# A change to a kernel

A Trainium2 kernel in raw Bass. Each change is traced through the code before it is run; then its result is given, and at the end why.

## The inputs

The reference program's inputs, by name, type and shape:

~~~text
x: float32 [8, 256, 256]
cond_1024: float32 [8, 256]
ctx_1024: float32 [8, 77, 256]
mask_BxS2_bf1: bool [8, 77]
mask_SxS_bk0: bool [256, 256]
L0_xcond_adaLN_W: float32 [256, 2304]
L0_xcond_adaLN_b: float32 [2304]
L0_xcond_norm1_w: float32 [256]
L0_xcond_qkv_W: float32 [256, 768]
L0_xcond_attn_out_W: float32 [256, 256]
L0_xcond_normc_w: float32 [256]
L0_xcond_cq_W: float32 [256, 256]
L0_xcond_ck_W: float32 [256, 256]
L0_xcond_cv_W: float32 [256, 256]
L0_xcond_co_W: float32 [256, 256]
L0_xcond_norm2_w: float32 [256]
L0_xcond_mlp_W1: float32 [256, 1024]
L0_xcond_mlp_b1: float32 [1024]
L0_xcond_mlp_W2: float32 [1024, 256]
L0_xcond_mlp_b2: float32 [256]
L1_xcond_w_ada: float32 [256, 2304]
L1_xcond_b_ada: float32 [2304]
L1_xcond_w_qkv: float32 [256, 768]
L1_xcond_b_qkv: float32 [768]
L1_xcond_w_so: float32 [256, 256]
L1_xcond_b_so: float32 [256]
L1_xcond_w_q: float32 [256, 256]
L1_xcond_b_q: float32 [256]
L1_xcond_w_kv: float32 [256, 512]
L1_xcond_b_kv: float32 [512]
L1_xcond_w_co: float32 [256, 256]
L1_xcond_b_co: float32 [256]
L1_xcond_w_m1: float32 [256, 2048]
L1_xcond_b_m1: float32 [2048]
L1_xcond_w_m2: float32 [1024, 256]
L1_xcond_b_m2: float32 [256]
L2_xcond_W_mod: float32 [256, 1536]
L2_xcond_b_mod: float32 [1536]
L2_xcond_W_qkv: float32 [256, 768]
L2_xcond_b_qkv: float32 [768]
L2_xcond_W_proj: float32 [256, 256]
L2_xcond_b_proj: float32 [256]
L2_xcond_W_qc: float32 [256, 256]
L2_xcond_b_qc: float32 [256]
L2_xcond_W_kvc: float32 [256, 512]
L2_xcond_b_kvc: float32 [512]
L2_xcond_W_cproj: float32 [256, 256]
L2_xcond_b_cproj: float32 [256]
L2_xcond_W_mlp1: float32 [256, 1024]
L2_xcond_b_mlp1: float32 [1024]
L2_xcond_W_mlp2: float32 [1024, 256]
L2_xcond_b_mlp2: float32 [256]
L3_xcond_ln_gamma: float32 [256]
L3_xcond_ln_beta: float32 [256]
L3_xcond_Wq: float32 [256, 256]
L3_xcond_Wk: float32 [256, 256]
L3_xcond_Wv: float32 [256, 256]
L3_xcond_router_W: float32 [768, 3]
L3_xcond_router_b: float32 [3]
L3_xcond_e_w1: float32 [3, 768, 512]
L3_xcond_e_b1: float32 [3, 512]
L3_xcond_e_w2: float32 [3, 512, 256]
L3_xcond_e_b2: float32 [3, 256]
L3_xcond_gate_w1: float32 [768, 256]
L3_xcond_gate_b1: float32 [256]
L3_xcond_gate_w2: float32 [256, 256]
L3_xcond_gate_b2: float32 [256]
L3_xcond_out_w: float32 [256, 256]
L3_xcond_out_b: float32 [256]
~~~

## The kernel

This version passes the check below. Parts that the changes do not touch are left out, as marked.

~~~python
from contextlib import ExitStack
import concourse.bass as bass
from concourse import mybir
ALU = mybir.AluOpType
ACT = mybir.ActivationFunctionType
F32 = mybir.dt.float32
U8 = mybir.dt.uint8
I32 = mybir.dt.int32
AX_X = mybir.AxisListType.X
P = 128
B, S, D = 8, 256, 256
SC = 77
SCP = 96
H, HD = 16, 16
CT = D // P
QT = S // P
HPT = P // HD
PAIR = 2
# ... lines 19 to 21 left out
E_N, RH = 3, 512
# ... lines 23 to 25 left out
SCALE = HD ** -0.5
# ... lines 27 to 30 left out
SELF = {0: (2, 2), 1: (4, 1), 2: (2, 2)}
# ... lines 32 to 34 left out
class Mark:
    def __init__(self, sem, per):
        self.sem, self.per, self.credit = sem, per, max(per)
    def base(self, l):
        return self.credit + TURNS * sum(self.per[:l])
    def of(self, l, i, k):
        return i * self.per[l] + (self.base(l) + k)
# ... lines 42 to 48 stand in the diff
    return [a, 2 * a, 2 * a + c, 2 * a + 2 * c]
def between(l):
# ... lines 51 to 59 stand in the diff
    m = [f"M{x}" for x in range(HT_N if l == 1 else HT_N // 2)]
    first = [(x, 0) for x in m]
    if l == 1:
        first[5:5] = [("T2", 1)]
    else:
        first[4:4] = [("T2", 1)]
    first[1:1] = [("OC", 1)]
    return first + [("MO", 0)] + [(x, 1) for x in m] + [("MO", 1)]
def projection_uses(l):
    both = lambda *names: [(n, j, o) for j in range(PAIR) for n, o in names]
    if l < 3:
        uses = both(("T0", "A"))
        uses += both(("K", "A" if l == 0 else "V"), ("Q", "A"), ("V0", "V"))
        owner = {"VC": "A", "O": "V", "T1": "A", "QC": "A", "OC": "V", "T2": "A", "MO": "V"}
        rest = [x for step in sorted(between(l)) for x in between(l)[step]] + tail(l)
        uses += [(n, j, owner.get(n, "V" if l == 1 else "A")) for n, j in rest]
    else:
        uses = both(("T0", "A"), ("VC", "A"))
        uses += both(("Q", "A")) + both(("S", "A")) + both(("PT", "A"))
        uses += both(("EV", "A")) + both(("RL", "A")) + both(("RT", "V"))
        uses += both(*[(f"M{m}", "A") for m in range(M3 // 2)])
        uses += both(*[(f"E{e}", "V") for e in range(E_N)])
        uses += both(("GO", "V")) + both(("RR", "A")) + both(("OUT", "V"))
    return uses
NSELF = [PAIR * groups(SELF[l][0]) for l in range(3)]
NCROSS = PAIR * groups(CROSS[0])
NG = [n + NCROSS for n in NSELF] + [0]
USES = [projection_uses(l) for l in range(4)]
INDEX = [{(n, j): k for k, (n, j, _) in enumerate(u)} for u in USES]
# ... lines 89 to 94 stand in the diff
           ("L1_xcond_b_qkv", 6), ("L1_xcond_b_q", 2), ("L1_xcond_b_kv", 4), ("L1_xcond_b_m1", 16),
           ("L2_xcond_b_qkv", 6), ("L2_xcond_b_qc", 2), ("L2_xcond_b_kvc", 4), ("L2_xcond_b_mlp1", 8),
           ("L3_xcond_ln_gamma", 2), ("L3_xcond_ln_beta", 2), ("L3_xcond_e_b1", 12), ("L3_xcond_gate_b1", 2)]
ROW, NROW = {}, 0
# ... lines 99 to 106 left out
KEY_BANKS = CT * ((B * SC + 511) // 512)
# ... lines 108 to 111 left out
def mod_rows(KM, l):
    n = (0, 9 * D, 18 * D, 24 * D)
    return KM[0:B].rearrange("p j c h s -> p (j c h s)")[:, n[l]:n[l + 1]]
def padded(VP, j, t, n):
    return VP[0:n, j, t].rearrange("p h e (u d) -> p h (e u) d", d=HD)[:, :, 0:4:3, :]
# ... lines 117 to 121 left out
def build(nc, a, out):
    A = lambda l, n: a[f"L{l}_xcond_{n}"]
    with ExitStack() as ctx:
        def sb(name, shape, dt=F32):
            return ctx.enter_context(nc.sbuf_tensor(name, shape, dt))
        def sem(name):
            return ctx.enter_context(nc.semaphore(name))
# ... lines 129 to 131 left out
        KM = sb("KM", [P, PAIR, CT, HPT, S])
# ... lines 133 to 138 left out
        kT = sb("kT", [P, PAIR, CT, S])
# ... lines 140 to 144 left out
        kcT = sb("kcT", [P, CT, B * SC])
# ... lines 146 to 153 left out
        maskS = sb("maskS", [P, QT, S])
        maskC = sb("maskC", [P, B, SC])
        maskCj = sb("maskCj", [P, PAIR, SC])
        maskSw = sb("maskSw", [P, QT * S // 4], I32)
        maskCw = sb("maskCw", [P, B * SC // 4], I32)
# ... lines 159 to 167 left out
        left1 = maskS[:, :, :].rearrange("p t k -> p (t k)")[:, 0:4 * SC].rearrange("p (h k) -> p h k", h=4)
        left2 = maskC[:, :, :].rearrange("p (n h) k -> p n h k", n=2)
        rden = sb("rden", [P, CT * S])
        sums = sb("sums", [P, PAIR, QT, H])
        rsum = sb("rsum", [P, QT, H])
        stats = sb("stats", [P, PAIR, QT, 6])
# ... lines 174 to 179 stand in the diff
        ranchor = sb("ranchor", [E_N, B + 1])
        ranc = sb("ranc", [E_N, PAIR])
        rb = sb("rb", [E_N, 1])
# ... lines 183 to 186 left out
        scratch = nc.dram_tensor("gate_rows", [3, B, 3 * D], F32, kind="Internal").ap()
        bank = [ctx.enter_context(nc.psum_tensor(f"bank{n}", [P, 512], F32)) for n in range(8)]
        pj, ps, pt, po, pn = bank[0:2], bank[2:4], bank[4:6], bank[6], bank[7]
# ... lines 190 to 195 stand in the diff
        s_phase = sem("engine_done_with_layer")
        s_pre_full = sem("prelude_bank_full")
        s_pre_empty = sem("prelude_bank_emptied_by_scalar")
        s_rows = sem("modulation_rows_bank_emptied_by_vector")
        s_pre_dve = sem("prelude_vector_step")
        s_pre_act = sem("prelude_scalar_step")
# ... lines 202 to 213 stand in the diff
        var_ready = mark("variance_ready", [2 * n for n in NLN])
        rstd_ready = mark("rstd_ready", [2 * n for n in NLN])
        xh_ready = mark("tokens_normalised", [2 * n for n in NLN])
        rope_ready = mark("rope_done", [4, 0, 0, 0])
        scored = mark("scores_ready", NG)
        maxed = mark("max_ready", NG)
        exped = mark("exp_ready", NG)
        chosen = mark("topk_applied", [0, NCROSS, 0, 0])
        turned = mark("probs_transposed", NG)
        copied = [mark(f"probsT_copied_{n}", [sum(by_vector(l, g) == (n == "vector") for g in range(NG[l])) for l in range(4)]) for n in ("scalar", "vector")]
        sums_turned = mark("denominators_transposed", [4, 4, 4, 0])
        sums_copied = mark("denominators_copied", [4, 4, 4, 0])
        spread = mark("denominators_spread", [4, 4, 4, 0])
        summed = mark("values_summed", NG)
        normed = mark("heads_normalised", [4, 4, 4, 0])
# ... lines 229 to 235 stand in the diff
        dve_own = mark("vector_own_step", DVE_LINKS)
        def region(buf, at, *shape):
            n = 1
# ... lines 239 to 243 left out
            elif len(shape) == 3:
# ... lines 245 to 261 left out
        W3 = lay(w_even, [("out", CT, D), ("e1a", E_N, CT, RH), ("g1a", CT, D), ("r", 4, E_N), ("ra", CT, E_N)])
# ... lines 263 to 266 left out
        kp = lambda w: w.rearrange("(k p) n -> p k n", p=P)
        LOADS = [
            [("qkv", "qkv_W"), ("so", "attn_out_W"), ("cq", "cq_W"), ("ck", "ck_W"), ("cv", "cv_W"), ("co", "co_W"), ("m1", "mlp_W1"), ("m2", "mlp_W2")],
# ... lines 270 to 276 stand in the diff
        VC = lambda l, name: ROW[f"L{l}_xcond_{name}"]
        BK = {1: VC(1, "b_qkv") + 2, 2: VC(2, "b_qkv") + 2}
        BV = {(1, 0): VC(1, "b_qkv") + 4, (2, 0): VC(2, "b_qkv") + 4, (1, 1): VC(1, "b_kv") + 2, (2, 1): VC(2, "b_kvc") + 2}
        BKC = {1: VC(1, "b_kv"), 2: VC(2, "b_kvc")}
        B1 = {0: VC(0, "mlp_b1"), 1: VC(1, "b_m1"), 2: VC(2, "b_mlp1")}
        MOD = {0: [(0, 1, 2), (3, 4, 5), (6, 7, 8)], 1: [(0, 1, 2), (3, 4, 5), (6, 7, 8)], 2: [(0, 1, 2), None, (3, 4, 5)]}
        def wait_full(eng, l, i, name, j):
            eng.wait_ge(full.sem, full.of(l, i, INDEX[l][name, j] + 1))
        def wait_taken(eng, l, i, name, j):
            k = INDEX[l][name, j]
            m = emptied[USES[l][k][2]]
            eng.wait_ge(m.sem, m.of(l, i, ORDER[l][k]))
        def wait_free(eng, l, i, name, j, *needs):
# ... lines 290 to 292 left out
            least = {owner: ORDER[l][last] - (0 if k >= 2 else emptied[owner].per[l])}
# ... lines 294 to 297 left out
            for owner, k_ in least.items():
                eng.wait_ge(emptied[owner].sem, emptied[owner].of(l, i, k_))
# ... lines 300 to 302 left out
        def wait_group(eng, m, l, i, n, start=0):
            if n >= start:
                eng.wait_ge(m.sem, m.of(l, i, n - start + 1))
            else:
                eng.wait_ge(m.sem, m.before(l, i, m.per[l] + n - start + 1))
        def wait_copied(eng, l, i, n):
            g = n % NG[l]
            m = copied[by_vector(l, g)]
# ... lines 311 to 317 stand in the diff
            g, per = n - NSELF[l] * cross, H // hg
            return cross, g // (QT * per), g // per % QT, g % per * hg, hg, kts, SCP if cross else kts * P, SCP if cross else P
        def layer_done(eng, l):
            eng.drain().then_inc(s_phase, 1)
            eng.wait_ge(s_phase, 5 * (l + 1))
        def hidden(j, l):
            if l == 3:
# ... lines 325 to 330 stand in the diff
            sp.dma_start(crow, a["cond_1024"]).then_inc(s_in, 16)
            ctx_tok = stage[0:SC, 0:B * D].rearrange("p (b d) -> p b d", b=B)
            sp.dma_start(ctx_tok, a["ctx_1024"].rearrange("b s d -> s b d")).then_inc(s_in, 16)
# ... lines 334 to 340 left out
            for l, n in enumerate(("adaLN_b", "b_ada", "b_mod")):
                sp.dma_start(mod_rows(KM, l), A(l, n).rearrange("(o n) -> o n", o=1).to_broadcast([B, ADA_N[l]])).then_inc(s_in, 16)
            for l, n in enumerate(("adaLN_W", "w_ada", "W_mod")):
                sp.dma_start(WA[str(l)], kp(A(l, n))).then_inc(s_ada[l], 16)
                if l == 0:
                    sp.dma_start(X[:, :, :, :].rearrange("p b t d -> p (b t) d"), a["x"].rearrange("b (t p) d -> p (b t) d", p=P)).then_inc(s_in, 16)
                    sp.dma_start(maskSw[:, :].rearrange("p (t k) -> p t k", t=QT), a["mask_SxS_bk0"].rearrange("(t p k) -> p t k", p=P, t=QT)).then_inc(s_in, 16)
                    sp.dma_start(maskCw[:, :], a["mask_BxS2_bf1"].rearrange("(o k) -> o k", o=1).to_broadcast([P, B * SC // 4])).then_inc(s_in, 16)
                    sp.dma_start(cosT[:, :], a["rope_cos"]).then_inc(s_in, 16)
                    sp.dma_start(sinT[:, :], a["rope_sin"]).then_inc(s_in, 16)
                    sp.dma_start(rb[:, :], A(3, "router_b").rearrange("(e o) -> e o", o=1)).then_inc(s_in, 16)
            for name, src in LOADS[0]:
                sp.dma_start(W[0][name], kp(A(0, src))).then_inc(s_w[0], 16)
            for l in range(3):
                sp.wait_ge(s_rows, ROWS_IN[l])
                for n, m in enumerate(MOD[l]):
                    g = (m or MOD[l][0])[2]
                    sp.dma_start(scratch[l, :, n * D:(n + 1) * D], mod_rows(KM, l)[:, g * D:(g + 1) * D]).then_inc(s_gates_out, 16)
# ... lines 359 to 361 left out
            for l in range(4):
                r = 0
                for n in BROWS[l]:
                    v = A(l, n)
# ... lines 366 to 368 left out
                    else:
                        sp.dma_start(brow[:, r, :], v.rearrange("(o n) -> o n", o=1).to_broadcast([P, D])).then_inc(s_brow, 16)
# ... lines 371 to 381 stand in the diff
                    sp.dma_start(W[3]["g1"], kp(A(3, "gate_w1")[0:4 * P, :])).then_inc(s_w[3], 16)
                    for e in range(E_N):
                        sp.dma_start(W[3]["e1"][:, e], kp(A(3, "e_w1")[e, 0:4 * P, :])).then_inc(s_w[3], 16)
                        sp.dma_start(W[3]["e2"][:, e], kp(A(3, "e_w2")[e])).then_inc(s_w[3], 16)
                else:
                    for name, src in LOADS[l + 1]:
                        sp.dma_start(W[l + 1][name], kp(A(l + 1, src))).then_inc(s_w[l + 1], 16)
                if l == 3:
                    with sp.Fori(0, TURNS) as i:
                        for j in range(PAIR):
                            sp.wait_ge(added.sem, added.of(3, i, j + 1))
                            sp.dma_start(out[bass.ds(i * PAIR + j, 1)].rearrange("o (t p) d -> p (o t) d", p=P),
                                         X[:, bass.ds(i * PAIR + j, 1)].rearrange("p o t d -> p (o t) d")).then_inc(s_out, 16)
                    sp.wait_ge(s_out, 16 * B)
                else:
                    sp.wait_ge(s_pre_empty, KEYS_IN[l])
                    with sp.Fori(0, TURNS) as i:
                        for j in range(PAIR):
# ... lines 400 to 421 stand in the diff
            pool.wait_ge(s_pre_pool, 1)
            nc.gpsimd.affine_select(out=ident[:, :], in_=ident[:, :], compare_op=ALU.not_equal, fill=1.0,
# ... lines 424 to 432 stand in the diff
            pool.wait_ge(s_gates_out, 16 * 9)
            for j in range(PAIR):
                nc.gpsimd.memset(KM[:, j].rearrange("p c h s -> p (c h s)"), 0.0).then_inc(s_const, 1)
            pool.drain().then_inc(s_phase, 1)
            pool.wait_ge(s_phase, 5)
            def inverse(l, i, k):
                pool.wait_ge(var_ready.sem, var_ready.of(l, i, k + 1))
                nc.gpsimd.tensor_tensor(rstd[:, k % 2, :], ve[:, k % 2, :], mhalf[:, 0:QT], ALU.pow).then_inc(rstd_ready.sem, 1)
            def pick(l, i, j):
                b = i * PAIR + j
                if l < 3:
                    last = emptied["A"]
                    k = INDEX[l]["T2", j]
                    pool.wait_ge(last.sem, last.before(l, i, ORDER[l][k]))
                    if l == 0:
                        nc.gpsimd.tensor_copy(maskCj[:, j, :], maskC[:, bass.ds(b, 1), :].rearrange("p o k -> p (o k)"))
                    nc.gpsimd.tensor_copy(cols[:, j, :], mods[:, l, :, bass.ds(b, 1)].rearrange("p c o -> p (c o)"))
                else:
                    pool.wait_ge(added.sem, added.before(l, i, j + 1))
                    nc.gpsimd.tensor_copy(anc[:, j, :], anchor[:, :, bass.ds(b, 1)].rearrange("p c o -> p (c o)"))
                    nc.gpsimd.tensor_copy(ranc[:, j:j + 1], ranchor[:, bass.ds(b, 1)])
                    nc.gpsimd.tensor_copy(kT[:, j, :, 0:SC], kcT[:, :, bass.ds(b * SC, SC)])
                src = ctxnT if l == 2 else ctxT
                nc.gpsimd.tensor_copy(cs[:, j, :, 0:SC], src[:, :, bass.ds(b * SC, SC)]).then_inc(picked.sem, 1)
# ... lines 457 to 463 stand in the diff
                        inverse(l, i + 1, k)
            for l in range(4):
# ... lines 466 to 472 left out
                turn(l, TURNS - 1, False)
                if l < 3:
# ... lines 475 to 480 stand in the diff
                uses[0] += 1
                if 1 <= u - 2 <= ROWS_IN[2]:
                    pe.wait_ge(s_rows, u - 2)
                elif u >= 2:
# ... lines 485 to 507 left out
            for l in range(3):
                pe.wait_ge(s_rows, ROWS_IN[l])
                b_ = pre_bank()
                rows = mod_rows(KM, l)
# ... lines 512 to 533 left out
            def context_keys(l):
                src = ctxnT if l == 2 else ctxT
                for c in range(CT):
                    for n in range(0, B * SC, 512):
                        w = min(512, B * SC - n)
                        b_ = pre_bank()
                        mm(b_[:, 0:w], [(W[l]["ck"][:, k, c * P:(c + 1) * P], src[:, k, n:n + w]) for k in range(CT)]).then_inc(s_pre_full, 1)
            def to_channels(l, i, j, n):
                pe.wait_ge(xh_ready.sem, xh_ready.of(l, i, 2 * n + j + 1))
# ... lines 543 to 560 left out
            def use(l, i, name, j):
# ... lines 562 to 564 left out
                if name == "VC":
                    pe.wait_ge(picked.sem, picked.of(l, i, j + 1))
                    b_ = wait_free(pe, l, i, "VC", j)
                    mm(b_[0:SCP, 0:D], [(cs[:, j, k, :], w["cv"][:, k, :]) for k in range(CT)]).then_inc(full.sem, 1)
                elif name in ("O", "OC"):
                    cross = name == "OC"
                    pe.wait_ge(normed.sem, normed.of(l, i, 2 * cross + j + 1))
                    tokens_out(l, i, name, j, w["co" if cross else "so"], 0, o)
                elif name in ("T1", "T2"):
                    to_channels(l, i, j, int(name[1]))
                elif name == "QC":
                    channels_out(l, i, "QC", j, w["cq"], 0, x, "T1")
                elif name == "MO":
# ... lines 578 to 580 left out
                elif l == 1:
                    m = int(name[1:])
                    b_ = wait_free(pe, l, i, name, j, "T2")
                    for half in range(2):
                        at = half * HID + m * P
                        last = mm(b_[:, half * S:(half + 1) * S], [(w["m1"][:, k, at:at + P], x(k)) for k in range(CT)])
                    last.then_inc(full.sem, 1)
                else:
                    channels_out(l, i, name, j, w["m1"], 2 * int(name[1:]) * P, x, "T2")
            def attentions(l, i):
                e = ends(l)
                for step in range(NG[l] + SUM_LAG):
                    if step < NG[l]:
                        n = step
                        cross, j, qt, h0, hg, kts, width, kp_ = parts(l, n)
                        if n in (0, *e):
                            if l == 0 and not cross:
# ... lines 598 to 604 stand in the diff
                            keys = KM[:, j, h // HPT, h % HPT, 0:SCP] if cross else (
                                KM[:, j, h // HPT, h % HPT, qt * P:(qt + 1) * P] if kts == 1 else KM[:, j, h // HPT, h % HPT, :])
                            last = nc.tensor.matmul(ps[n % 2][:, x * width:(x + 1) * width], qT[:, j, h // HPT, qt * P:(qt + 1) * P], keys, start=True, stop=True)
                        last.then_inc(scored.sem, 1)
                    if 0 <= step - 2 < NG[l]:
                        n = step - 2
                        cross, j, qt, h0, hg, kts, width, kp_ = parts(l, n)
                        if l == 1 and cross:
                            pe.wait_ge(chosen.sem, chosen.of(l, i, n - NSELF[l] + 1))
# ... lines 614 to 616 left out
                        for x in range(hg):
                            for k in range(kts):
                                at = (x * kts + k) * P
                                keys_ = SC if cross else P
                                last = nc.tensor.transpose(pt[n % 2][0:keys_, at:at + P], probs[:, n % 4, x * width + k * P:x * width + k * P + keys_], ident[:, :])
                        last.then_inc(turned.sem, 1)
                    if step - 2 in e:
                        k = e.index(step - 2)
                        pe.wait_ge(spread.sem, spread.of(l, i, k + 1))
                        for t in range(QT):
                            for c in range(CT):
                                last = nc.tensor.transpose(pn[:, c * S + t * P:c * S + (t + 1) * P], rden[:, t * D + c * P:t * D + (c + 1) * P], ident[:, :])
                        last.then_inc(sums_turned.sem, 1)
                    if 0 <= step - SUM_LAG < NG[l]:
                        n = step - SUM_LAG
                        cross, j, qt, h0, hg, kts, width, kp_ = parts(l, n)
                        if n in (0, *e):
                            k = 2 * cross + j
                            if k:
                                pe.wait_ge(normed.sem, normed.of(l, i, k))
                            else:
                                pe.wait_ge(normed.sem, normed.before(l, i, 4))
                            wait_taken(pe, l, i, "VC" if cross else "V0", j)
                        wait_copied(pe, l, i, n)
                        for x in range(0, hg, 2):
# ... lines 642 to 644 left out
                            for u in range(2):
                                for k in range(kts):
                                    kt = qt if (kts == 1 and not cross) else k
# ... lines 648 to 653 left out
            for l in range(3):
                w = W[l]
                pe.wait_ge(s_w[l], LOADED[l])
                context_keys(l)
                pe.wait_ge(s_pre_empty, KEYS_IN[l])
                with pe.Fori(0, TURNS) as i:
                    for j in range(PAIR):
                        to_channels(l, i, j, 0)
                    for j in range(PAIR):
                        x = lambda k: hT[:, j, k, :]
                        channels_out(l, i, "K", j, w["qkv"], D, x, "T0")
# ... lines 665 to 667 left out
                    for name, j in tail(l):
                        use(l, i, name, j)
                layer_done(pe, l + 1)
# ... lines 671 to 676 stand in the diff
                    lhs = W3["e1a"][:, m // 4, k, m % 4 * P:(m % 4 + 1) * P] if m < 4 * E_N else W3["g1a"][:, k, (m - 4 * E_N) * P:(m - 4 * E_N + 1) * P]
                    last = nc.tensor.matmul(b_[:, m * B:(m + 1) * B], lhs, cT[:, k, :], start=(k == 0), stop=(k == CT - 1))
            mm(b_[0:E_N, M3 * B:(M3 + 1) * B], [(W3["ra"][:, k, :], cT[:, k, :]) for k in range(CT)]).then_inc(s_pre_full, 1)
            pe.wait_ge(s_pre_empty, KEYS_IN[3] + 1)
            with pe.Fori(0, TURNS) as i:
                for j in range(PAIR):
                    to_channels(l, i, j, 0)
                    pe.wait_ge(picked.sem, picked.of(l, i, j + 1))
                    b_ = wait_free(pe, l, i, "VC", j)
# ... lines 686 to 688 left out
                for j in range(PAIR):
                    b_ = wait_free(pe, l, i, "S", j, "Q")
                    for t in range(QT):
                        last = mm(b_[:, t * SC:(t + 1) * SC], [(qT[:, j, k, t * P:(t + 1) * P], kT[:, j, k, 0:SC]) for k in range(CT)])
                    last.then_inc(full.sem, 1)
                for j in range(PAIR):
                    pe.wait_ge(dve3.sem, dve3.of(l, i, 3 + j))
                    b_ = wait_free(pe, l, i, "PT", j)
                    for t in range(QT):
                        last = nc.tensor.transpose(b_[0:SC, t * P:(t + 1) * P], probs[:, j, t * SC:(t + 1) * SC], ident[:, :])
                    last.then_inc(full.sem, 1)
                for j in range(PAIR):
                    b_ = wait_free(pe, l, i, "EV", j, "PT", "VC")
# ... lines 702 to 705 left out
                for j in range(PAIR):
                    b_ = wait_free(pe, l, i, "RL", j, "EV")
                    mm(b_[0:E_N, 0:S], [(W3["r"][:, k, :], comb(j)(k)) for k in range(4)]).then_inc(full.sem, 1)
# ... lines 709 to 734 left out
        def _(act):
# ... lines 736 to 752 left out
            for l in range(3):
                b_ = pre_bank()
                at = 0
                for n, m in enumerate(MOD[l]):
                    if m is None:
                        continue
                    for what in range(2):
                        o = mods[:, l, 4 * n + 2 * what:4 * n + 2 * what + 2, :]
                        src = b_[:, at:at + CT * B].rearrange("p (c b) -> p c b", c=CT)
# ... lines 762 to 791 left out
            def channels(l, i, j, n):
# ... lines 793 to 806 left out
                last.then_inc(emptied["A"].sem, 1)
            def queries(l, i, j, cross):
# ... lines 809 to 818 left out
                last.then_inc(emptied["A"].sem, 1)
            def use(l, i, name, j):
# ... lines 821 to 826 left out
                elif name[0] == "M" and name != "MO":
# ... lines 828 to 830 left out
                    if l == 1:
                        nc.scalar.activation(hid[:, m, :], b_[:, 0:S], ACT.Silu, bias=vec[:, B1[l] + m:B1[l] + m + 1]).then_inc(silu_done.sem, 1)
                    else:
# ... lines 834 to 836 left out
                        last.then_inc(emptied["A"].sem, 1)
            def attentions(l, i):
                e = ends(l)
                for step in range(NG[l] + SUM_LAG):
# ... lines 841 to 846 left out
                    if step < NG[l]:
                        n = step
                        cross, j, qt, h0, hg, kts, width, kp_ = parts(l, n)
# ... lines 850 to 857 left out
                    if step - 2 in e:
                        k = e.index(step - 2) + 1
                        act.wait_ge(sums_turned.sem, sums_turned.of(l, i, k))
# ... lines 861 to 863 left out
            def values(l, i, j):
                wait_full(act, l, i, "VC", j)
                b_ = bank_of(l, "VC", j)
                if l == 3:
                    last = copy_(V3(VP, j), b_[0:SCP, 0:D])
                else:
                    last = copy_(padded(VP, j, 0, SCP), b_[0:SCP, 0:D].rearrange("p (h e d) -> p h e d", e=2, d=HD))
                last.then_inc(emptied["A"].sem, 1)
            for l in range(3):
                context_keys(l)
                with act.Fori(0, TURNS) as i:
                    for j in range(PAIR):
                        act.wait_ge(picked.sem, picked.of(l, i, j + 1))
                        channels(l, i, j, 0)
                    for j in range(PAIR):
                        if l == 0:
                            wait_full(act, l, i, "K", j)
                            act.wait_ge(added.sem, added.before(l, i, 5 + j))
                            copy_(kT[:, j].rearrange("p c s -> p (c s)"), bank_of(l, "K", j)[:, :]).then_inc(emptied["A"].sem, 1)
                        queries(l, i, j, 0)
# ... lines 884 to 889 stand in the diff
            b_ = pre_bank()
            copy_(anchor[:, :, :].rearrange("p m b -> p (m b)"), b_[:, 0:M3 * B])
            nc.scalar.activation(ranchor[:, 0:B], b_[0:E_N, M3 * B:(M3 + 1) * B], ACT.Identity, bias=rb[:, 0:1]).then_inc(s_pre_empty, 1)
            with act.Fori(0, TURNS) as i:
# ... lines 894 to 898 left out
                for j in range(PAIR):
                    act.wait_ge(dve3.sem, dve3.of(l, i, 1 + j))
                    b_ = bank_of(l, "S", j)
                    for t in range(QT):
                        last = nc.scalar.activation(probs[:, j, t * SC:(t + 1) * SC], b_[:, t * SC:(t + 1) * SC], ACT.Exp,
                                                    bias=nmax[:, j, t:t + 1], accum_out=small[:, j, t, 0:1])
                    last.then_inc(emptied["A"].sem, 1)
                for j in range(PAIR):
                    wait_full(act, l, i, "PT", j)
                    copy_(probsT[0:SCP, j, 0:S], bank_of(l, "PT", j)[0:SCP, 0:S]).then_inc(emptied["A"].sem, 1)
                for j in range(PAIR):
                    wait_full(act, l, i, "EV", j)
                    copy_(qT[:, j].rearrange("p c s -> p (c s)"), bank_of(l, "EV", j)[:, :]).then_inc(emptied["A"].sem, 1)
                for j in range(PAIR):
                    act.wait_ge(picked.sem, picked.of(l, i, j + 1))
                    wait_full(act, l, i, "RL", j)
                    ident_(logT[:, j, :], bank_of(l, "RL", j)[0:E_N, 0:S], bias=ranc[:, j:j + 1]).then_inc(emptied["A"].sem, 1)
                for j in range(PAIR):
                    wait_taken(act, l, i, "RT", j)
                    for t in range(QT):
                        last = nc.scalar.activation(rp[:, j, t, :], rp[:, j, t, :], ACT.Exp, accum_out=small[:, j, t, 1:2])
                    last.then_inc(act3.sem, 1)
                for j in range(PAIR):
                    hid = hidden(j, l)
                    for m in range(M3 // 2):
                        wait_full(act, l, i, f"M{m}", j)
                        b_ = bank_of(l, f"M{m}", j)
                        for x in range(2):
                            k = 2 * m + x
                            last = nc.scalar.activation(hid[:, k, :], b_[:, x * S:(x + 1) * S], ACT.Silu, bias=anc[:, j, k:k + 1])
                        last.then_inc(emptied["A"].sem, 1)
                for j in range(PAIR):
                    wait_taken(act, l, i, "GO", j)
                    g = kT[:, j].rearrange("p c s -> p (c s)")
                    nc.scalar.activation(g, g, ACT.Tanh, scale=0.5).then_inc(act3.sem, 1)
                for j in range(PAIR):
                    wait_full(act, l, i, "RR", j)
# ... lines 936 to 942 stand in the diff
                links[0] += 1
                ins.then_inc(dve_own.sem, 1)
            def settle():
                l, i = where
                dve.wait_ge(dve_own.sem, dve_own.of(l, i, links[0]))
# ... lines 948 to 955 left out
            ctx_tok = stage[0:SC, 0:B * D].rearrange("p (b d) -> p b d", b=B)
            st = rden[0:SC, 32:32 + 6 * B].rearrange("p (b s) -> p b s", b=B)
            mvc = rden[0:SC, 128:128 + 2 * B].rearrange("p (b s) -> p b s", b=B)
# ... lines 959 to 962 left out
            pre_link(nc.vector.tensor_scalar(rden[0:SC, 8:16], mvc[:, :, 1], EPS[2], None, ALU.add))
# ... lines 964 to 967 left out
            for l in range(3):
                for n in range(0, ADA_N[l], 512):
                    w = min(512, ADA_N[l] - n)
                    dve.wait_ge(s_pre_full, uses[0] + 1)
                    b_ = pj[uses[0] % 2]
                    uses[0] += 1
# ... lines 974 to 980 stand in the diff
            dve.drain().then_inc(s_phase, 1)
            dve.wait_ge(s_phase, 5)
            def statistics(l, i, j, n):
                b = i * PAIR + j
                hold(dve)
                for t in range(QT):
                    link(nc.vector.bn_stats(stats[:, j, t, :], X[:, bass.ds(b, 1), t, :].rearrange("p o d -> p (o d)")))
                settle()
                hold(dve)
# ... lines 990 to 993 left out
            def normalise(l, i, j, n):
                b = i * PAIR + j
                dve.wait_ge(rstd_ready.sem, rstd_ready.of(l, i, 2 * n + j + 1))
                for t in range(QT):
                    last = nc.vector.tensor_scalar(xh[:, j, t, :], X[:, bass.ds(b, 1), t, :].rearrange("p o d -> p (o d)"),
                                                   mv[:, j, t, 0:1], rstd[:, j, t:t + 1], ALU.subtract, ALU.mult)
                last.then_inc(xh_ready.sem, 1)
            def residual(l, i, j, n, name):
# ... lines 1002 to 1004 left out
                u = kT[:, j].rearrange("p c s -> p (c s)").rearrange("p (t d) -> p t d", t=QT)
# ... lines 1006 to 1009 left out
                if n == 0:
                    dve.wait_ge(gates_in[j].sem, gates_in[j].of(l, i, 16))
# ... lines 1012 to 1022 left out
                dve.wait_ge(added.sem, added.of(l, i, 2 * n + j + 1))
            def rope(l, i, j, name):
# ... lines 1025 to 1037 left out
                nc.vector.tensor_tensor(r, r, swap, ALU.add).then_inc(rope_ready.sem, 1)
            def keys(l, i, j):
                wait_full(dve, l, i, "K", j)
# ... lines 1041 to 1050 left out
            def spread_sums(l, i, j, cross):
                wait_group(dve, exped, l, i, ends(l)[2 * cross + j] - 1)
                if l == 1 and cross:
                    dve.wait_ge(chosen.sem, chosen.of(l, i, ends(l)[2 + j] - NSELF[l]))
# ... lines 1055 to 1057 left out
                nc.vector.tensor_copy(o, rsum[:, :, :].unsqueeze(3).to_broadcast([P, QT, H, HD])).then_inc(spread.sem, 1)
            def heads_out(l, i, j, cross):
                wait_group(dve, summed, l, i, ends(l)[2 * cross + j] - 1)
                o = oT[:, j].rearrange("p c s -> p (c s)")
                bias = BV.get((l, cross))
                dve.wait_ge(sums_copied.sem, sums_copied.of(l, i, 2 * cross + j + 1))
# ... lines 1064 to 1079 left out
            def maxima(l, i, n):
                cross, j, qt, h0, hg, kts, width, kp_ = parts(l, n)
                wait_group(dve, scored, l, i, n)
# ... lines 1083 to 1111 left out
            def strike(l, i, n):
                cross, j, qt, h0, hg, kts, width, kp_ = parts(l, n)
# ... lines 1114 to 1146 left out
            def turn(l, i, more):
# ... lines 1148 to 1159 left out
                    for name, j in tail(l):
# ... lines 1161 to 1164 left out
                        elif name == "MO":
# ... lines 1166 to 1168 left out
                            if j == 0 and more:
                                for x in range(PAIR):
                                    statistics(l, i + 1, x, 0)
                                wait_taken(dve, l, i, "T2", PAIR - 1)
                                for x in range(PAIR):
                                    normalise(l, i + 1, x, 0)
                        elif l == 1 and name[0] == "M":
                            hid, m = hidden(j, l), int(name[1:])
                            dve.wait_ge(silu_done.sem, silu_done.of(l, i, j * HT_N + m + 1))
                            b_ = bank_of(l, name, j)
                            c = B1[l] + HT_N + m
                            nc.vector.scalar_tensor_tensor(hid[:, m, :], b_[:, S:2 * S], vec[:, c:c + 1], hid[:, m, :], ALU.add, ALU.mult).then_inc(emptied["V"].sem, 1)
# ... lines 1181 to 1200 left out
            def last_layer(l, i, more):
                links[0] = FIRST
                where[:] = [l, i]
                for j in range(PAIR):
                    wait_full(dve, l, i, "S", j)
                    sc = bank_of(l, "S", j)[:, 0:QT * SC].rearrange("p (t k) -> p t k", t=QT)
                    nc.vector.tensor_reduce(nmax[:, j, 0:QT], sc, AX_X, ALU.max, negate=True).then_inc(dve3.sem, 1)
                for j in range(PAIR):
                    wait_taken(dve, l, i, "S", j)
# ... lines 1210 to 1221 left out
                for j in range(PAIR):
                    act3_k = 1 + j
                    dve.wait_ge(act3.sem, act3.of(l, i, act3_k))
# ... lines 1225 to 1254 left out
                for j in range(PAIR):
# ... lines 1256 to 1258 left out
                    dve.wait_ge(act3.sem, act3.of(l, i, 3 + j))
# ... lines 1260 to 1295 left out
~~~

## The check

Each version is built for the chip and then run in the instruction-level simulator with its race detector on. The run must end, and the outputs must be finite and agree with the reference within bounds. A version can fail by a data race, a semaphore race, a deadlock, NaN or inf, wrong values, a read of memory that it has not written, or a refusal by the build. The simulator fills memory that was never written with NaN and refuses most reads of bytes that still belong to an earlier tile. The race detector takes semaphore waits and drains, with what follows from them, as order. Queue order serves between TensorE's matmuls and transposes, except in the row-tile case below; on another engine it does not order a compute instruction's write after an earlier compute instruction's read, whatever the distance. It also counts as data races, when nothing orders them, two engines on one PSUM bank and 32-partition quadrant, reads included; two matmuls from different row tiles of one tiling mode into one bank and quadrant; and two Pool instructions in which different Q7 cores both read or both write the same 16 partitions, the cores being counted from each operand's start partition. A wait on an engine's compute instruction covers its earlier compute instructions. Most reads of SBUF or PSUM bytes last written under another tensor's name are refused, padding included.

## Change 1, to the kernel above

~~~diff
--- before.py
+++ after.py
@@ -42,7 +42,9 @@
     def before(self, l, i, k):
         return i * self.per[l] + (self.base(l) - self.per[l] + k)
 SUM_LAG = 4
-VALUES_AT, OUT_AT, TURN_AT, QUERY_AT = SUM_LAG - 1, SUM_LAG, 6, 7
+VALUES_AT, OUT_AT = SUM_LAG - 1, SUM_LAG
+TURN_AT = (((8, 6), (6, 6), (8, 6)), (10, 9, 10))
+SP_HEADS = 5
 RES_LAG, NORM_LAG = 0, 1
 def ends(l):
     a, c = NSELF[l] // 2, NCROSS // 2
@@ -51,9 +53,9 @@
     e = ends(l)
     at = {}
     for j in range(PAIR):
-        for d, name in ((VALUES_AT, "VC"), (OUT_AT, "O"), (TURN_AT, "T1"), (QUERY_AT, "QC")):
+        for d, name in ((VALUES_AT, "VC"), (OUT_AT, "O"), (TURN_AT[0][l][j], "T1"), (TURN_AT[0][l][j] + 1, "QC")):
             at.setdefault(e[j] + d, []).append((name, j))
-    for d, name in ((OUT_AT, "OC"), (TURN_AT, "T2")):
+    for d, name in ((OUT_AT, "OC"), (TURN_AT[1][l], "T2")):
         at.setdefault(e[2] + d, []).append((name, 0))
     return at
 def tail(l):
@@ -89,6 +91,8 @@
 ORDER = [[sum(x[2] == u[k][2] for x in u[:k + 1]) for k in range(len(u))] for u in USES]
 COUNT = {o: [sum(x[2] == o for x in u) for u in USES] for o in "AV"}
 NLN = (3, 3, 3, 1)
+KEY_HEADS = (range(0, SP_HEADS), range(SP_HEADS, HPT))
+KEY_DMAS = [len(h) for h in KEY_HEADS]
 def by_vector(l, n):
     return n % 2 == 1 and not (l == 1 and n >= NSELF[l])
 VECTORS = [("L0_xcond_norm1_w", 2), ("L0_xcond_normc_w", 2), ("L0_xcond_norm2_w", 2), ("L0_xcond_mlp_b1", 8),
@@ -174,6 +178,7 @@
         mv = sb("mv", [P, PAIR, QT, 2])
         ve = sb("ve", [P, PAIR, QT])
         rstd = sb("rstd", [P, PAIR, QT])
+        warm = sb("warm", [P, 2])
         mhalf = sb("mhalf", [P, 8])
         anchor = gates[:, 0, 1, 0:M3 * B].rearrange("p (m b) -> p m b", b=B)
         anc = sb("anc", [P, PAIR, M3])
@@ -190,6 +195,7 @@
         s_in = sem("inputs_landed")
         s_ada = [sem(f"ada_landed{l}") for l in range(3)]
         s_w = [sem(f"weights_landed{l}") for l in range(4)]
+        s_w3 = sem("more_weights_landed3")
         s_brow = sem("bias_rows_landed")
         s_const = sem("constants_made")
         s_mask = sem("masks_made")
@@ -202,12 +208,14 @@
         s_pre_pool = sem("prelude_pool_step")
         s_gates_out = sem("gate_rows_stored")
         s_out = sem("outputs_stored")
-        s_held = [sem("tensor_held"), sem("vector_held")]
-        vector_engine = [None]
+        s_held = {}
         credited = []
-        def mark(name, per):
+        def mark(name, per, credit=True):
             m = Mark(sem(name), tuple(per))
-            credited.append(m)
+            if credit:
+                credited.append(m)
+            else:
+                m.credit = 0
             return m
         full = mark("projection_bank_full", [len(u) for u in USES])
         emptied = {"A": mark("bank_emptied_by_scalar", COUNT["A"]), "V": mark("bank_emptied_by_vector", COUNT["V"])}
@@ -229,7 +237,7 @@
         added = mark("residual_added", [6, 6, 6, 2])
         picked = mark("batch_columns_copied", [2, 2, 2, 2])
         gates_in = [mark(f"gates_landed{j}", [16, 16, 16, 0]) for j in range(PAIR)]
-        keys_in = [mark(f"masked_keys_landed{j}", [256, 256, 256, 0]) for j in range(PAIR)]
+        keys_in = [[mark(f"masked_keys_landed{j}_{q}", [2 * 16 * KEY_DMAS[q]] * 3 + [0], credit=q == 0) for q in range(2)] for j in range(PAIR)]
         act3 = mark("layer3_scalar_step", [0, 0, 0, 4])
         silu_done = mark("silu_ready", [0, PAIR * HT_N, 0, 0])
         dve3 = mark("layer3_vector_step", [0, 0, 0, 4])
@@ -270,7 +278,7 @@
             [("qkv", "w_qkv"), ("so", "w_so"), ("cq", "w_q"), ("ckv", "w_kv"), ("co", "w_co"), ("m1", "w_m1"), ("m2", "w_m2")],
             [("qkv", "W_qkv"), ("so", "W_proj"), ("cq", "W_qc"), ("ckv", "W_kvc"), ("co", "W_cproj"), ("m1", "W_mlp1"), ("m2", "W_mlp2")],
         ]
-        LOADED = [16 * len(x) for x in LOADS] + [16 * 18]
+        LOADED = [16 * len(x) for x in LOADS] + [16 * 11]
         BROWS = [["mlp_b2"], ["b_so", "b_co", "b_m2"], ["b_proj", "b_cproj", "b_mlp2"], ["e_b2", "gate_b2", "out_b"]]
         BROW_AT = [{2: 0}, {0: 0, 1: 1, 2: 2}, {0: 0, 1: 1, 2: 2}]
         BROW_N = [16 * len(x) for x in BROWS]
@@ -311,7 +319,7 @@
             k = sum(by_vector(l, x) == by_vector(l, g) for x in range(g + 1))
             eng.wait_ge(m.sem, m.of(l, i, k) if n >= 0 else m.before(l, i, k))
         def hold(eng):
-            eng.sem_inc(s_held[eng is vector_engine[0]], 1)
+            eng.sem_inc(s_held[eng], 1)
         def parts(l, n):
             cross = n >= NSELF[l]
             hg, kts = CROSS if cross else SELF[l]
@@ -325,6 +333,19 @@
                 return KM[:, j].rearrange("p c h s -> p (c h) s")
             buf = probs if j == 0 else probsT
             return buf[:, :, :].rearrange("p a (b s) -> p (a b) s", s=S)
+        def mask_keys(eng, l, i, cross, j, q):
+            if cross:
+                wait_group(eng, scored, l, i, ends(l)[j] - 1)
+            elif l == 0:
+                eng.wait_ge(rope_ready.sem, rope_ready.of(l, i, 2 * j + 1))
+            else:
+                wait_taken(eng, l, i, "K", j)
+            if q:
+                hold(eng)
+            for h in KEY_HEADS[q]:
+                rows = slice(HD * h, HD * (h + 1))
+                src = kcT[rows, :, bass.ds((i * PAIR + j) * SC, SC)] if cross else kT[rows, j, :, :]
+                eng.dma_start(KM[rows, j, :, h, 0:SC if cross else S], src).then_inc(keys_in[j][q].sem, 16)
         block = ctx.enter_context(nc.Block())
         @block.sync
         def _(sp):
@@ -371,11 +392,11 @@
                         r += 1
                 if l == 3:
                     for e in range(E_N):
-                        sp.dma_start(W3["e1a"][:, e], A(3, "e_w1")[e, 4 * P:6 * P, :].rearrange("(k p) n -> p k n", p=P)).then_inc(s_w[3], 16)
-                    sp.dma_start(W3["g1a"], kp(A(3, "gate_w1")[4 * P:6 * P, :])).then_inc(s_w[3], 16)
-                    sp.dma_start(W3["r"], kp(A(3, "router_W")[0:4 * P, :])).then_inc(s_w[3], 16)
-                    sp.dma_start(W3["ra"], kp(A(3, "router_W")[4 * P:6 * P, :])).then_inc(s_w[3], 16)
-                    sp.dma_start(W3["out"], kp(A(3, "out_w"))).then_inc(s_w[3], 16)
+                        sp.dma_start(W3["e1a"][:, e], A(3, "e_w1")[e, 4 * P:6 * P, :].rearrange("(k p) n -> p k n", p=P)).then_inc(s_w3, 16)
+                    sp.dma_start(W3["g1a"], kp(A(3, "gate_w1")[4 * P:6 * P, :])).then_inc(s_w3, 16)
+                    sp.dma_start(W3["r"], kp(A(3, "router_W")[0:4 * P, :])).then_inc(s_w3, 16)
+                    sp.dma_start(W3["ra"], kp(A(3, "router_W")[4 * P:6 * P, :])).then_inc(s_w3, 16)
+                    sp.dma_start(W3["out"], kp(A(3, "out_w"))).then_inc(s_w3, 16)
                 elif l == 2:
                     for n, src in (("ck", "Wk"), ("cv", "Wv"), ("wq", "Wq"), ("g2", "gate_w2")):
                         sp.dma_start(W[3][n], kp(A(3, src))).then_inc(s_w[3], 16)
@@ -400,22 +421,14 @@
                             sp.wait_ge(added.sem, added.before(l, i, 5 + j))
                             sp.dma_start(gates[:, j].rearrange("p g d -> p (g d)"),
                                          scratch[l, bass.ds(i * PAIR + j, 1), :].to_broadcast([P, 3 * D])).then_inc(gates_in[j].sem, 16)
-                        for j in range(PAIR):
-                            if l == 0:
-                                sp.wait_ge(rope_ready.sem, rope_ready.of(l, i, 2 * j + 1))
-                            else:
-                                wait_taken(sp, l, i, "K", j)
-                            for h in range(HPT):
-                                sp.dma_start(KM[HD * h:HD * (h + 1), j, :, h, :], kT[HD * h:HD * (h + 1), j, :, :]).then_inc(keys_in[j].sem, 16)
-                        for j in range(PAIR):
-                            wait_group(sp, scored, l, i, (j + 1) * NSELF[l] // 2 - 1)
-                            for h in range(HPT):
-                                sp.dma_start(KM[HD * h:HD * (h + 1), j, :, h, 0:SC],
-                                             kcT[HD * h:HD * (h + 1), :, bass.ds((i * PAIR + j) * SC, SC)]).then_inc(keys_in[j].sem, 16)
+                        for cross in range(2):
+                            for j in range(PAIR):
+                                mask_keys(sp, l, i, cross, j, 0)
                 if l < 3:
                     layer_done(sp, l + 1)
         @block.gpsimd
         def _(pool):
+            s_held[pool] = sem("pool_held")
             for m in credited:
                 pool.sem_inc(m.sem, m.credit)
             nc.gpsimd.memset(ident[:, :], 0.0).then_inc(s_pre_pool, 1)
@@ -424,9 +437,10 @@
                                     base=0, pattern=[[-1, P]], channel_multiplier=1).then_inc(s_const, 1)
             nc.gpsimd.memset(mods[:, :, :, :].rearrange("p l c b -> p (l c b)"), 0.0).then_inc(s_const, 1)
             nc.gpsimd.memset(cs[:, :, :, :].rearrange("p j c k -> p (j c k)"), 0.0).then_inc(s_pre_pool, 1)
+            nc.gpsimd.memset(warm[:, :], 0.0).then_inc(s_pre_pool, 1)
             nc.gpsimd.memset(mhalf[:, :], -0.5).then_inc(s_pre_pool, 1)
             nc.gpsimd.memset(VP[:, :].rearrange("p j t h e w -> p (j t h e w)"), 0.0).then_inc(s_const, 1)
-            pool.wait_ge(s_pre_pool, 3)
+            pool.wait_ge(s_pre_pool, 4)
             pool.wait_ge(s_pre_dve, PRE_DVE_VAR)
             nc.gpsimd.tensor_tensor(rden[0:SC, 16:24], rden[0:SC, 8:16], mhalf[0:SC, :], ALU.pow).then_inc(s_pre_pool, 1)
             pool.wait_ge(s_pre_full, PRE_MODS)
@@ -457,7 +471,12 @@
             def turn(l, i, more):
                 for j in range(PAIR):
                     pick(l, i, j)
+                if l < 3:
+                    for j in range(PAIR):
+                        mask_keys(pool, l, i, 0, j, 1)
                 for k in range(2, 2 * NLN[l]):
+                    if k < 4:
+                        mask_keys(pool, l, i, 1, k - 2, 1)
                     inverse(l, i, k)
                 if more:
                     for k in range(PAIR):
@@ -475,6 +494,7 @@
                     layer_done(pool, l + 1)
         @block.tensor
         def _(pe):
+            s_held[pe] = sem("tensor_held")
             uses = [0]
             def pre_bank():
                 u = uses[0]
@@ -598,7 +618,8 @@
                                 pe.wait_ge(rope_ready.sem, rope_ready.of(l, i, 2 * j + 2))
                             else:
                                 wait_taken(pe, l, i, "QC" if cross else "Q", j)
-                            pe.wait_ge(keys_in[j].sem, keys_in[j].of(l, i, 256 if cross else 128))
+                            for q in range(2):
+                                pe.wait_ge(keys_in[j][q].sem, keys_in[j][q].of(l, i, 16 * KEY_DMAS[q] * (1 + cross)))
                         wait_group(pe, exped, l, i, n - 2)
                         for x in range(hg):
                             h = h0 + x
@@ -671,6 +692,7 @@
             l, w = 3, W[3]
             pe.wait_ge(s_w[3], LOADED[3])
             context_keys(3)
+            pe.wait_ge(s_w3, 16 * 7)
             b_ = pre_bank()
             for m in range(M3):
                 for k in range(CT):
@@ -884,6 +906,7 @@
                     attentions(l, i)
                     for name, j in tail(l):
                         use(l, i, name, j)
+                    nc.scalar.activation(warm[:, 1:2], warm[:, 0:1], ACT.Exp)
                 layer_done(act, l + 1)
             l = 3
             context_keys(3)
@@ -936,7 +959,7 @@
                     copy_(hT[:, j].rearrange("p c s -> p (c s)"), bank_of(l, "RR", j)[:, :]).then_inc(emptied["A"].sem, 1)
         @block.vector
         def _(dve):
-            vector_engine[0] = dve
+            s_held[dve] = sem("vector_held")
             links = [0]
             where = [None, None]
             def link(ins):
@@ -974,7 +997,7 @@
                     r = mod_rows(KM, l)[:, n:n + w]
                     nc.vector.tensor_tensor(r, b_[0:B, 0:w], r, ALU.add).then_inc(s_rows, 1)
             dve.wait_ge(s_pre_full, PRE_RAW)
-            dve.wait_ge(s_pre_pool, 4)
+            dve.wait_ge(s_pre_pool, 5)
             for b in range(B):
                 pre_link(nc.vector.tensor_scalar(ctx_tok[:, b, :], ctx_tok[:, b, :], mvc[:, b, 0:1], rden[0:SC, 16 + b:17 + b], ALU.subtract, ALU.mult), False)
             assert pre[0] == PRE_DVE_CTX, pre[0]
~~~

### Trace

1. Hunks in order.
   - `TURN_AT` becomes a table, `QUERY_AT` goes, and `SP_HEADS = 5` is new. `between` takes T1/QC offsets per layer and `j`, and T2 offsets per layer.
   - `KEY_HEADS`, `KEY_DMAS` are new.
   - `warm` [P, 2] is a new SBUF tensor.
   - `s_w3` is a new semaphore.
   - `s_held` becomes a dict keyed by engine; `mark` gains `credit`.
   - `keys_in` becomes two marks per `j`.
   - `LOADED[3]` goes from 16*18 to 16*11.
   - `hold` uses the dict; `mask_keys` is new.
   - Seven SP loads move to `s_w3`.
   - SP issues only heads 0–4 of the key copies into `KM`.
   - Pool makes its held semaphore, memsets `warm`, waits 4 instead of 3 on `s_pre_pool`, and issues heads 5–7 in `turn`.
   - PE makes its held semaphore, waits on both `keys_in[j][q]`, and waits on `s_w3`.
   - ACT adds an Exp on `warm` at each turn's end.
   - DVE makes its held semaphore and waits 5 on `s_pre_pool`.

2. `between`. For layer 0, `SELF` gives 2 heads per group, so 16/2*2 = 16 groups per `j` and a = 16. The value of `CROSS` is left out. With c as the cross groups per `j`, ends = [16, 32, 32+c, 32+2c]. For layer 0: VC0 19, O0 20, T1_0 24, QC0 25, VC1 35, O1 36, T1_1 38, QC1 39, OC0 36+c, T2_0 42+c. Layer 1 (a = 8): VC0 11, O0 12, T1_0 14, QC0 15, VC1 19, O1 20, T1_1 22, QC1 23, OC0 20+c, T2_0 25+c.
   Are these steps still reached? The loops run to NG + 4. In layer 0 T2_0 at 42+c must be below 36+2c, so c must exceed 6; in layer 1, 25+c < 20+2c asks c > 5. `left1` has four heads of 77 in a group view, which suggests hg = 4 and c = 2*16/4 = 8. Then layer 0 has T2_0 at 50 below 52, and layer 1 at 33 below 36. QC1 at 39 precedes the cross scores of `j` = 1 at step 40, and 23 precedes 24. The constant itself is unseen, so this rests on c = 8.

3. Does the bank order change? The former steps for layer 0 were T1_0 22, QC0 23, T1_1 38, QC1 39, T2_0 46. The sorted sequence VC, O, T1, QC, VC, O, T1, QC, OC, T2 is the same, and `INDEX`, `ORDER` and `USES` are rebuilt from `between` anyway. In layer 1 QC0 at 15 still precedes VC1 at 19.
   Could a later QC overwrite live queries? `qT[:, 0]` serves self scores up to step 15 in layer 0 and 7 in layer 1; QC0 comes at 25 and 15. Could a late T1_0 find `xh[:, 0]` overwritten? Its next write is the cross `heads_out` for `j` = 0, which comes before OC0 and needs cross scores that need QC0. That order is data dependence through waits. It closes.

4. Weights. Layer 3 on `s_w[3]`: ck, cv, wq, g2 are 4, g1 is 1, and e1 and e2 for three experts are 6; 11 DMAs, 176. On `s_w3`: three e1a, g1a, r, ra, out are 7, and PE waits `16 * 7`. Each wait asks the full count of its semaphore, so no partial completion can meet it. `context_keys(3)` reads `W[l]["ck"]`, covered by 176. The first read of `W3["e1a"]` follows the 112 wait, and the later reads of `r` and `out` are PE's own after it. It closes.

5. Key counts. `KEY_DMAS` = [5, 3], since HPT = 128/16 = 8. Per turn q = 0 adds 2*16*5 = 160 and q = 1 adds 96. PE waits 80 or 160 for q = 0, and 48 or 96 for q = 1. In layer 0, turn 0 the q = 1 waits are 48 and 96 with credit 0; a middle turn i = 2 has 2*96+48 = 240; layer 1, turn 0 has base 4*96 = 384, with TURNS = 4 from B/PAIR, and waits 432. For q = 0 the credit is 160, both in `base` and in `pool.sem_inc`.
   Is a missing credit harmful? Credit serves `before`, and `keys_in` is only used with `of`. The Trainium skill on DMA asks a DMA semaphore to be 0 at first DMA use, which q = 1 meets on its Pool queue.

6. Can two sets of increments meet one wait? Cross copies for `j` wait for `scored` at `ends(l)[j] - 1`, which PE posts after its self wait on both q. For `j` = 0 that is scored 16 and for `j` = 1 scored 32 in layer 0, the old bounds. The next turn's self copies in layer 0 follow `rope_ready`, behind ACT's K copy and its `added.before(l, i, 5 + j)`; that residual follows PE work after the cross wait. In layers 1 and 2 they follow `wait_taken(eng, l, i, "K", j)`, a DVE event after DVE's previous-turn residuals. So each increment set starts after the previous wait passed. The three DMAs in a set are all counted.

7. Memory behind the Pool copies. Heads 5–7 write partitions 80–127 in 16-row pieces; SP's write 0–79; disjoint. Overwriting `KM` after scores is ordered by step 6. The source `kT` is written before `rope_ready` or K taken. Its later overwrite as `u` in `residual` comes after O, which needs scores, which needs both `keys_in` waits.
   `kcT` is the weaker case: SP waits `s_pre_empty` at `KEYS_IN[l]`, but does Pool? Pool's cross copies wait on `scored`, posted by PE after `pe.wait_ge(s_pre_empty, KEYS_IN[l])`. That gives ACT's writes as earlier. The next layer's `kcT` follows `layer_done`, which PE joins only after its key waits.
   Both operands are SBUF float32, 16 rows by 2 by 256 or 77, plain copies, which SWDGE may do. Partition steps stay in dim 0.

8. Pool's queue as a possible cycle. Per turn: pick 0, 1; self keys 0, 1; cross 0; inverse 2; cross 1; inverse 3, 4, 5; next turn's inverse 0, 1. Self keys need K; K needs T0, whose `channels` waits `picked`, already issued, and xh from the previous turn's inverse 0, 1. Cross 0 needs scores 0–15. Inverse 2 needs the variance after O0 at step 20, which needs no cross key. Cross 1 needs scores to 31; PE passes T1_0 at 24 thanks to inverse 2. Inverse 3 needs O1 at 36, after score 31; cross 0 is already delivered for step 32. Cross 1 is needed at 40. In layer 1 the same chain runs 7, 12, 15, 20, 24 and T1_0 at 14 uses inverse 2. In the last turn `more` drops only the final inverses. Layer 3 has `range(2, 2)`, empty, and the self call is under `l < 3`. No cycle.

9. Prelude counts. `s_pre_pool`: ident 1, cs 2, warm 3, mhalf 4, so the wait for 4 covers mhalf, and the `pow` result makes 5, which DVE awaits. The wait for 1 before `affine_select` can only be met by ident. Any further reader of that semaphore in left-out lines cannot be checked.

10. `warm`. ACT reads column 0 after having waited on `picked`, posted by Pool after the memset, so the bytes are written and ordered. ACT writes column 1, nobody reads it, and no byte is both read and written by the instruction. Rewrites across turns: turn i+1's T0 increment by ACT covers the earlier Exp; PE's K or Q group follows T0, and ACT waits on that before its next `warm` write. Exp(0) = 1 is finite. `warm` holds 8 bytes per partition.

11. `hold`. Visible calls use dve and, through `mask_keys` with q = 1, pool; pe has an entry too. SP always passes q = 0 and needs none. Nothing printed waits on these semaphores. They are created inside the engine bodies, so `ctx` releases them before the block's own exit; how the builder treats that is not shown and carries no finding.

12. Weighing: no fault follows from the printed lines. The riskiest new access is Pool's cross copy out of `kcT` into `KM`, closed by `wait_group(eng, scored, l, i, ends(l)[j] - 1)` together with PE's `KEYS_IN[l]` wait. The remaining doubt is in left-out lines and in the semaphores made inside the block. The forecast is that the version passes.

Verdict before the run: it passes the check (chance of passing: 82 in 100).

### Result

The version passed the check.

## Why change 1 passed

A near version produced NaN or inf:

~~~text
NonfiniteError: dt.float32@warm_set:[[1, 128], [1, 1]]_acted has 128 nonfinite elements, 100%
~~~

From that version to this one:

~~~diff
--- before.py
+++ after.py
@@ -179,5 +179,5 @@
         ve = sb("ve", [P, PAIR, QT])
         rstd = sb("rstd", [P, PAIR, QT])
-        warm = sb("warm", [P, 1])
+        warm = sb("warm", [P, 2])
         mhalf = sb("mhalf", [P, 8])
         anchor = gates[:, 0, 1, 0:M3 * B].rearrange("p (m b) -> p m b", b=B)
@@ -907,5 +907,5 @@
                     for name, j in tail(l):
                         use(l, i, name, j)
-                    nc.scalar.activation(warm[:, :], warm[:, :], ACT.Exp)
+                    nc.scalar.activation(warm[:, 1:2], warm[:, 0:1], ACT.Exp)
                 layer_done(act, l + 1)
             l = 3
~~~

The version could most easily have broken at ACT's added line. Once per turn in layers 0 to 2 it runs `nc.scalar.activation(warm[:, 1:2], warm[:, 0:1], ACT.Exp)`. The check fails a version by NaN or inf, and the message above shows that this reaches even a buffer whose value no printed line uses.

Here the input is column 0, set by `nc.gpsimd.memset(warm[:, :], 0.0)` and never written again, so each run gives exp(0) = 1 in column 1. The memset comes before the copies in `pick` that raise `picked` above its credit, and ACT waits on those first.

The near version had `warm` at [P, 1] and used `warm[:, :]` as both input and output. Each Exp then took the previous result: 0 gives 1, then about 2.72, about 15.2, about 3.8e6, and the fifth exceeds float32 and is inf. With B/PAIR = 4 turns per layer the fifth falls in layer 1's first turn. That count is by hand; the message gives no turn. It does name `warm` with 128 nonfinite elements, 100%, which is every partition of that one column. The separate output column prevents the feedback.

Of the rest, the split key copies hold because PE waits on both `keys_in[j][q]`, with per-turn totals of 160 and 96.

The trace in hindsight. Step 10 decided it: "no byte is both read and written by the instruction" and "Exp(0) = 1 is finite" close the exact feedback that the near version met. Step 12 ranked Pool's `kcT` copy as the riskiest access instead; step 7 closes that one too. Step 2 rested on a guess of c = 8, since `CROSS` is left out, and step 9 left further readers of `s_pre_pool` open. Step 11 left open the semaphores made inside the engine bodies; the pass settles that the build accepts them, and shows that neither of the other two hides a fault in the simulator; it does not show that c is 8. The chip was not run.

To carry over. When a dummy activation is added inside a loop only for its side effect, iterate its value over all trips: an in-place Exp feeds on itself and overflows, while a fixed input column with a separate output column stays finite.
